# A change to a kernel

A Trainium2 kernel in raw Bass. Each change is traced through the code before it is run; then its result is given, and at the end why.

## The inputs

From the reference program:

~~~python
kernel_name = 'mk_gnn_preln_d4_gnn_r16_3c1c4b'
~~~

The reference program's inputs, by name, type and shape:

~~~text
x: float32 [3125, 128]
src: int32 [100000]
dst: int32 [100000]
edge_type_16: int32 [100000]
edge_weight: float32 [100000]
L0_gnn_W1: float32 [128, 128]
L0_gnn_a_src1: float32 [4, 32]
L0_gnn_a_dst1: float32 [4, 32]
L0_gnn_b1: float32 [128]
L0_gnn_W2: float32 [128, 128]
L0_gnn_a_src2: float32 [4, 32]
L0_gnn_a_dst2: float32 [4, 32]
L0_gnn_b2: float32 [128]
L1_gnn_weights: float32 [4, 128, 128]
L2_gnn_Wself1: float32 [128, 128]
L2_gnn_Wneigh1: float32 [128, 128]
L2_gnn_b1: float32 [128]
L2_gnn_Wself2: float32 [128, 128]
L2_gnn_Wneigh2: float32 [128, 128]
L2_gnn_b2: float32 [128]
L2_gnn_Wself3: float32 [128, 128]
L2_gnn_Wneigh3: float32 [128, 128]
L2_gnn_b3: float32 [128]
L2_gnn_Wskip1: float32 [128, 128]
L2_gnn_Wskip2: float32 [128, 128]
L2_gnn_g1: float32 [128]
L2_gnn_beta1: float32 [128]
L2_gnn_g2: float32 [128]
L2_gnn_beta2: float32 [128]
L2_gnn_g3: float32 [128]
L2_gnn_beta3: float32 [128]
L2_gnn_a1: float32 []
L2_gnn_a2: float32 []
L2_gnn_a3: float32 []
L3_gnn_edge_emb_W: float32 [16, 32]
L3_gnn_msg_W: float32 [128, 160]
L3_gnn_msg_b: float32 [128]
L3_gnn_upd_W: float32 [128, 128]
L3_gnn_upd_b: float32 [128]
L3_gnn_ln_g: float32 [128]
L3_gnn_ln_b: float32 [128]
~~~

## The kernel

This version passes the check below. Parts that the changes do not touch are left out, as marked.

~~~python
from contextlib import ExitStack
import concourse.bass as bass
from concourse import mybir
F32 = mybir.dt.float32
I32 = mybir.dt.int32
ALU = mybir.AluOpType
ACT = mybir.ActivationFunctionType
AX = mybir.AxisListType
N = 3125
D = 128
E = 100000
HEADS = 4
HC = D // HEADS
TYPES = 16
TP = 125
NT = N // TP
CH = 7
# ... lines 18 to 27 stand in the diff
    def __call__(self, ins):
        ins.then_inc(self.sem, 1)
        self.n += 1
        self.eng.wait_ge(self.sem, self.n + self.off)
def sweep(eng, n, body):
    def at(t):
        return (NT * n + t) % 3, (NT * n + t) // 3
    body(0, *at(0))
    with eng.Fori(0, 7) as i:
        for u in range(3):
            slot, turn = at(1 + u)
# ... lines 39 to 56 stand in the diff
                 out):
    with ExitStack() as ctx:
        def sb(name, shape, dt=F32):
            return ctx.enter_context(nc.sbuf_tensor(name, shape, dt))
        sems = {}
        def S(name):
            if name not in sems:
                sems[name] = ctx.enter_context(nc.semaphore(name))
            return sems[name]
        count_d = nc.dram_tensor("edge_count", [N * NP + JUNK, 1], F32).ap()
        weight_d = nc.dram_tensor("edge_weight_sum", [N * NP + JUNK, 1], F32).ap()
        count_m = count_d[0:N * NP, :].rearrange("(n d) o -> n (d o)", d=NP)
        weight_m = weight_d[0:N * NP, :].rearrange("(n d) o -> n (d o)", d=NP)
        table_d = nc.dram_tensor("message_table", [TYPES * N, D], F32).ap()
        agg_d = nc.dram_tensor("message_sum", [N + JUNK, D], F32).ap()
        fm = sb("feature_major", [128, 9 * NP])
        def arr(k):
            return fm[:, k * NP:(k + 1) * NP]
        X, Dinv, H, Sf, Df, P0, P1, P2, P3 = (arr(k) for k in range(9))
        seg = fm[0:TP, 5 * NP:9 * NP].rearrange("p (h n) -> p h n", h=HEADS)
        tiles = sb("tiles", [128, 3 * NP])
        A = [tiles[0:TP, s * NP:(s + 1) * NP] for s in range(3)]
        NM = sb("node_major", [TP, NT, D])
        hs = sb("stationary_tile", [TP, 3, D])
        edges = sb("edges", [TP, 3, EC], I32)
        srcI, dstI, typeI = (edges[:, k, :] for k in range(3))
# ... lines 83 to 92 left out
        def col(name):
            if name not in col_at:
                col_at[name] = len(col_at)
                assert len(col_at) <= 64
            return cols[:, col_at[name]:col_at[name] + 1]
        s8 = sb("s8", [TP, NT * HEADS])
        s2 = sb("s2", [TP, NT * HEADS])
# ... lines 100 to 107 stand in the diff
              for s in range(3)]
# ... lines 109 to 138 stand in the diff
        SIN = [H, Df, Sf]
        NM_ATT, NM_V, NM_S, NM_MSG, NM_LAST = [1, 2], [3, 4, 5], [6, 7, 8], 9, 10
        SEG_ALL = [HEADS * NT * (k + 1) + 3 * HEADS for k in range(2)]
        BIG = ctx.enter_context(nc.psum_tensor("BIG", [128, CH, 512], F32))
        SM = ctx.enter_context(nc.psum_tensor("SM", [128, 512], F32))
# ... lines 144 to 167 left out
        def _(sp):
# ... lines 169 to 171 left out
            for n, a in vec:
                a = a if len(a.shape) == 1 else a.rearrange("h c -> (h c)")
                sp.dma_start(col(n), a.rearrange("(p o) -> p o", o=1)).then_inc(S("params"), 16)
            for n, a in (("a1", a1), ("a2", a2), ("a3", a3)):
                sp.dma_start(col(n), a.rearrange("(o k) -> o k", o=1).to_broadcast([128, 1])).then_inc(S("params"), 16)
            sp.dma_start(msge[:, :], msgW[:, D:D + 32]).then_inc(S("params"), 16)
            sp.dma_start(msgb_row[:, :], msgb.rearrange("(o p) -> o p", o=1)).then_inc(S("params"), 16)
# ... lines 179 to 193 stand in the diff
                        sp.wait_ge(S("seg_step"), t * HEADS + (HEADS * NT * k + HEADS))
                    else:
                        sp.wait_ge(S("tile_free"), t + (NT * (k - 2) + 1))
                    sp.dma_start(A[s], matrix[bass.ds(t * TP, TP), :] if not isinstance(t, int)
                                 else matrix[t * TP:(t + 1) * TP, :]).then_inc(S(f"tile_in{s}"), 16)
                sweep(sp, k, body)
            def attention(layer):
                for q in range(CH):
                    base = 25 * (CH * layer + q)
                    def body(t, s, turn):
                        sp.wait_ge(S("w_made"), t + (base + 1))
# ... lines 205 to 210 stand in the diff
                if layer:
                    sp.wait_ge(S("attended"), 1 * CH)
                stream(count_m, k)
                k += 1
# ... lines 215 to 220 stand in the diff
            for j in range(3):
                stream(count_m, k)
                k += 1
            for j in range(TYPES):
                sp.wait_ge(S("table_made"), j + 1)
# ... lines 226 to 233 left out
        def _(pool):
            o = Order(pool, S("pool_order"))
            o(nc.gpsimd.memset(A[0], 0.0))
            pool.nop().then_inc(S("zero_tile"), 1)
            o(nc.gpsimd.memset(ones_m, 1.0))
            o(nc.gpsimd.memset(mean_m, 1.0 / D))
            for m in (ident, selA, selB, denA, denB, block_m):
                o(nc.gpsimd.memset(m, 0.0))
            o(nc.gpsimd.memset(pick[:, :, :], 0.0))
# ... lines 243 to 256 stand in the diff
                o(nc.gpsimd.memset(pick[HC * h:HC * h + 1, h, :], 1.0))
            for g, (sel, den) in enumerate(((selA, denA), (selB, denB))):
                for e in range(2):
# ... lines 260 to 313 stand in the diff
            pool.wait_ge(S("gather_index"), 1)
            gather(0, 0)
# ... lines 316 to 337 stand in the diff
            pe.nop().then_inc(S("tile_free"), 3)
            pe.nop().then_inc(S("hp_free"), 3)
            def mm(out_ap, lhsT, rhs, start=True, stop=True):
                return nc.tensor.matmul(out_ap, lhsT, rhs, start=start, stop=stop)
            def product(terms, sources_ready, done):
                for sem, v in sources_ready:
                    pe.wait_ge(S(sem), v)
                for b in range(CH):
                    for j, (w, a) in enumerate(terms):
                        last = mm(big[:, b, :], w, a[:, b * CW:(b + 1) * CW], j == 0, j == len(terms) - 1)
# ... lines 348 to 352 left out
            def to_node_major(a, ready):
                for sem, v in ready:
                    pe.wait_ge(S(sem), v)
                for t in range(NT):
                    last = nc.tensor.transpose(bigT[0:TP, t, :], a[:, t * TP:(t + 1) * TP], ident)
                last.then_inc(S("turned"), 1)
            def to_feature_major(ready):
                for sem, v in ready:
                    pe.wait_ge(S(sem), v)
# ... lines 362 to 372 stand in the diff
                    pe.wait_ge(S(f"tile_in{s}"), (turn + 1) * 16)
                    pe.wait_ge(S("hs_ready"), t + (25 * j + 1))
                    first, stop = isinstance(t, int) and t == 0, isinstance(t, int) and t == NT - 1
                    for b in range(CH):
                        last = mm(big[:, b, :], hs[:, s, :], A[s][:, b * CW:(b + 1) * CW], first, stop)
                    last.then_inc(S("tile_free"), 1)
# ... lines 379 to 382 left out
            for layer in range(2):
# ... lines 384 to 386 left out
                product([(W, H if layer == 0 else P1)], [("gat_in", 1) if layer == 0 else ("attended", CH)], "gat_h")
                product([(asel, H)], [("gat_h_copied", layer + 1), ("gat_sel", layer + 1)], "gat_s")
                product([(adel, H)], [("gat_s_copied", layer + 1)], "gat_d")
# ... lines 390 to 410 stand in the diff
                        for b in range(CH):
                            last = mm(big[:, b, :], ones_m[0:TP, :], A[s][:, b * CW:(b + 1) * CW], first, stop)
                        last.then_inc(S("deg_used"), 1)
# ... lines 414 to 443 left out
                    def body(t, s, turn):
                        pe.wait_ge(S("hp_made"), t * 2 + (2 * base + 2))
                        pe.wait_ge(S("w_made"), t + (base + 4))
                        first, stop = isinstance(t, int) and t == 0, isinstance(t, int) and t == NT - 1
                        for h in range(HEADS):
                            g, e = h // 2, h % 2
                            last = mm(BIG[:, g, 0:CW], hp[s][:, g, e * 128:(e + 1) * 128], U[s][:, h, :],
                                      first and e == 0, stop and e == 1)
                        last.then_inc(S("hp_free"), 1)
# ... lines 453 to 482 left out
            for t in range(NT):
                last = mm(bigT[0:TP, t, :], H[:, t * TP:(t + 1) * TP], asel)
            last.then_inc(S("msg_x"), 1)
            pe.wait_ge(S("nm_ready"), NM_MSG)
            for k in range(TYPES):
# ... lines 488 to 510 stand in the diff
            to_node_major(X, [("x_final", 1)])
        @block.scalar
        def _(act):
            o = Order(act, S("act_order"))
            A_ = nc.scalar.activation
# ... lines 516 to 530 left out
                def body(t, s, turn):
                    act.wait_ge(S("tile_free"), t + (NT * j + 1))
                    src_t = NM[:, t, :] if isinstance(t, int) else NM[:, bass.ds(t, 1), :].rearrange("p o n -> p (o n)")
                    A_(hs[:, s, :], src_t, ACT.Copy).then_inc(S("hs_ready"), 1)
# ... lines 535 to 537 left out
            for layer in range(2):
# ... lines 539 to 541 left out
                A_(ch(Sf), big, ACT.Copy).then_inc(S("gat_s_copied"), 1)
                act.wait_ge(S("gat_d"), layer + 1)
                A_(ch(Df), big, ACT.Copy).then_inc(S("gat_d_copied"), 1)
                turned_skip[0] += 1
                copy_nm()
# ... lines 547 to 565 stand in the diff
                    if q >= 2:
                        act.wait_ge(S("u_made"), 25 * HEADS * (CH * layer + q - 1))
                    for k in range(2):
                        for h in range(HEADS):
                            n = ((layer * CH + q) * 2 + k) * HEADS + h
                            act.wait_ge(S("row_made"), n + 1)
                            A_(rows[:, q % 2, k, h, :], BIG[0:TP, 4 + h % 2, 0:CW], ACT.Copy).then_inc(S("row_copied"), 1)
                copy_rows(0)
                for q in range(CH):
                    if q + 1 < CH:
# ... lines 576 to 581 stand in the diff
                            sc = s2[:, c:c + 1] if isinstance(t, int) else s2[:, bass.ds(c, 1)]
                            A_(U[s][:, h, :], U[s][:, h, :], ACT.Exp, bias=sc).then_inc(S("exp_made"), 1)
                    sweep(act, CH * layer + q, body)
                    act.wait_ge(S("hp_free"), base + NT + 3)
                    A_(accs[:, :, :], BIG[:, 0:2, 0:CW], ACT.Copy).then_inc(S("acc_copied"), 1)
                    act.wait_ge(S("att_scaled"), layer * CH + q + 1)
                    A_(P1[:, q * CW:(q + 1) * CW], P1[:, q * CW:(q + 1) * CW], ACT.Relu,
                       bias=col("b1") if layer == 0 else col("b2")).then_inc(S("attended"), 1)
# ... lines 590 to 617 left out
            A_(TR, bigT[0:TP, 0:TYPES, :], ACT.Copy).then_inc(S("table_types_copied"), 1)
            for k in range(TYPES):
                act.wait_ge(S("table_sum"), k + 1)
                if k >= 2:
                    act.wait_ge(S(f"table_out{k % 2}"), 16 * (k // 2))
# ... lines 623 to 645 stand in the diff
        def _(dve):
            v = nc.vector
            o = Order(dve, S("dve_order"))
            dve.nop().then_inc(S("seg_step"), 3 * HEADS)
            dve.nop().then_inc(S("w_made"), 3)
# ... lines 651 to 670 left out
            dve.wait_ge(S("params"), 16 * n_loads)
            dve.wait_ge(S("fm_turned"), 1)
# ... lines 673 to 703 stand in the diff
                o(v.tensor_scalar(adel, block_m, col("ad1" if layer == 0 else "ad2"), None, ALU.mult))
                signal("gat_sel")
                dve.wait_ge(S("turned"), 2 * layer + 1)
                o(v.tensor_copy(s1[:, :].rearrange("p (t h) -> p t h", h=HEADS),
                                bigT[0:TP, 0:NT, :].rearrange("p t (h c) -> p t h c", c=HC)[:, :, :, 0]))
                o(v.tensor_scalar(s8[:, :], s1[:, :], 0.8, None, ALU.mult))
                o(v.tensor_scalar(s2[:, :], s1[:, :], 0.2, None, ALU.mult))
# ... lines 711 to 735 stand in the diff
                    o(v.tensor_scalar(ch(Dinv), big, 1.0, None, ALU.max))
                    signal("deg_read")
                    o(v.reciprocal(Dinv, Dinv))
# ... lines 739 to 749 stand in the diff
                o(v.tensor_tensor(P0, P0, Df, ALU.add))
                o(v.scalar_tensor_tensor(P0, P0, 0.2, P0, ALU.mult, ALU.max))
                o(v.tensor_tensor(P1, Df, P0, ALU.subtract))
# ... lines 753 to 759 left out
                for q in range(CH):
                    n = CH * layer + q
                    base = NT * n
                    def logits(t, s):
                        dve.wait_ge(S("hp_free"), t + (base + 1))
                        for h in range(HEADS):
                            c = t * HEADS + h
                            sc = s8[:, c:c + 1] if isinstance(t, int) else s8[:, bass.ds(c, 1)]
                            v.scalar_tensor_tensor(U[s][:, h, :], rows[:, q % 2, 0, h, :], sc, rows[:, q % 2, 1, h, :],
                                                   ALU.add, ALU.max).then_inc(S("u_made"), 1)
                    def body(t, s, turn):
                        if not (isinstance(t, int) and t == NT - 1):
# ... lines 772 to 779 stand in the diff
                    cut = slice(q * CW, (q + 1) * CW)
                    dve.wait_ge(S("att_placed"), n + 1)
                    o(v.tensor_tensor(P2[:, cut], P3[:, cut], H[:, cut], ALU.mult))
# ... lines 783 to 816 left out
            for j in range(3):
# ... lines 818 to 831 left out
                o(v.tensor_scalar(P3, P2, 0.0, col(f"a{j + 1}"), ALU.min, ALU.mult))
                o(v.scalar_tensor_tensor((Sf, Df, P2)[j], P2, 0.0, P3, ALU.max, ALU.add))
                signal("sage_prev")
# ... lines 835 to 843 stand in the diff
            dve.wait_ge(S("table_types_copied"), 1)
            for k in range(TYPES):
                if k >= 2:
# ... lines 847 to 853 stand in the diff
            signal("agg_scaled")
            dve.wait_ge(S("upd_out"), 1)
            o(v.scalar_tensor_tensor(ch(P1), big, col("updb"), ch(H), ALU.add, ALU.add))
# ... lines 857 to 884 left out
~~~

## The check

Each version is built for the chip and then run in the instruction-level simulator with its race detector on. The run must end, and the outputs must be finite and agree with the reference within bounds. A version can fail by a data race, a semaphore race, a deadlock, NaN or inf, wrong values, a read of memory that it has not written, or a refusal by the build. The simulator fills memory that was never written with NaN and refuses most reads of bytes that still belong to an earlier tile.

## Change 1, to the kernel above

~~~diff
--- before.py
+++ after.py
@@ -18,10 +18,11 @@
 CW = 448
 NP = CH * CW
 EC = E // TP
-NPAIR = EC // 2
-JUNK = 2 * TP
-ABSENT = -1e30
-assert TP * NT == N and NP >= N and EC % 4 == 0 and NT == 1 + 3 * 7 + 3
+G = 4
+STEPS = EC // G
+JUNK = G * TP
+ABSENT = 1e30
+assert TP * NT == N and NP >= N and STEPS * G == EC and STEPS % 2 == 0 and NT == 1 + 3 * 7 + 3
 class Order:
     def __init__(self, eng, sem):
         self.eng, self.sem, self.n, self.off = eng, sem, 0, 0
@@ -39,18 +40,20 @@
             body(i * 3 + (1 + u), slot, i + turn)
     for t in range(22, NT):
         body(t, *at(t))
-def pairs(eng, body, order=None, steps=0):
+def steps(eng, body, order=None, ordered=0):
     body(0, 0, True)
     body(1, 1, True)
     start = order.n if order else 0
-    with eng.Fori(1, NPAIR // 2) as i:
+    with eng.Fori(1, STEPS // 2) as i:
         for u in range(2):
             if order:
-                order.off = (i - 1) * (2 * steps)
+                order.off = (i - 1) * (2 * ordered)
             body(i * 2 + u, u, False)
     if order:
-        assert order.n == start + 2 * steps
-        order.n, order.off = start + 2 * steps * (NPAIR // 2 - 1), 0
+        assert order.n == start + 2 * ordered
+        order.n, order.off = start + 2 * ordered * (STEPS // 2 - 1), 0
+def group(i):
+    return slice(G * i, G * i + G) if isinstance(i, int) else bass.ds(i * G, G)
 def graph_layers(nc, x, src, dst, etype, eweight, W1, as1, ad1, b1, W2, as2, ad2, b2, LW,
                  Wself1, Wneigh1, sb1, Wself2, Wneigh2, sb2, Wself3, Wneigh3, sb3, Wskip1, Wskip2,
                  g1, beta1, g2, beta2, g3, beta3, a1, a2, a3, embW, msgW, msgb, updW, updb, lng, lnb,
@@ -100,8 +103,9 @@
         s1 = sb("s1", [TP, NT * HEADS])
         smax = sb("smax", [TP, NT, HEADS])
         ident, mean_m, ones_m, block_m = mat("ident"), mat("mean"), mat("ones"), mat("block")
-        junk_i = sb("junk_i", [TP, 4], I32)
-        junk_f = sb("junk_f", [TP, 4])
+        zeros = sb("zeros", [TP, 512])[:, :]
+        junk_i = sb("junk_i", [TP, 2 * G], I32)
+        junk_f = sb("junk_f", [TP, 2 * G])
         U = [tiles[0:TP, s * 1792:(s + 1) * 1792].rearrange("p (h n) -> p h n", h=HEADS) for s in range(3)]
         B = [tiles[0:TP, 5376 + s * CW:5376 + (s + 1) * CW] for s in range(3)]
         hp = [tiles[0:TP, 6720 + s * 512:6720 + (s + 1) * 512].rearrange("p (g n) -> p g n", g=2)
@@ -109,30 +113,30 @@
         smaxD = tiles[0:TP, 0:NT * D]
         accs = tiles[:, 8256:8256 + 2 * CW].rearrange("p (g n) -> p g n", g=2)
         rows = fm[0:TP, 3 * NP:3 * NP + 4 * 1792].rearrange("p (s k h n) -> p s k h n", s=2, k=2, h=HEADS)
-        e0 = 5 * NP
-        keyF = fm[0:TP, e0:e0 + EC]
-        junkD = fm[0:TP, e0 + EC:e0 + 2 * EC]
-        wF = fm[0:TP, e0 + 2 * EC:e0 + 3 * EC]
-        e1 = e0 + 3 * EC
-        eq = fm[0:TP, e1:e1 + 1000].rearrange("p (s a n) -> p s a n", s=2, a=2)
-        eqo = fm[0:TP, e1 + 1000:e1 + 1250]
-        msg = fm[0:TP, e1 + 1280:e1 + 1280 + 512].rearrange("p (s a n) -> p s a n", s=2, a=2)
-        summed = fm[0:TP, e1 + 1792:e1 + 1792 + 512].rearrange("p (s a n) -> p s a n", s=2, a=2)
-        gidx = fm[0:TP, e1 + 2304:e1 + 2304 + EC + 4].bitcast(I32)
-        keyW = fm[0:TP, e1 + 3112:e1 + 3112 + EC]
-        junkW = fm[0:TP, e1 + 3912:e1 + 3912 + EC]
-        earlier = sb("earlier", [TP, 2, 2 * TP])
-        ks = sb("key_slot", [TP, 2, 2])
-        ws = sb("value_slot", [TP, 2, 2, 2])
-        vs = sb("sum_slot", [TP, 2, 2, 2])
-        dup = sb("repeats", [TP, 2, 2])
-        jk = sb("junk_step", [TP, 2, 2])
-        idx = sb("target", [TP, 2, 2], I32)
-        jkw = sb("junk_step_w", [TP, 2, 2])
-        idxw = sb("target_w", [TP, 2, 2], I32)
-        gs = sb("gather_index", [TP, 2, 2], I32)
+        e0, ecp = 5 * NP, EC + 2 * G
+        keyF, junkD, wF, keyW, junkW = (fm[0:TP, e0 + k * ecp:e0 + (k + 1) * ecp] for k in range(5))
+        gidx = wF.bitcast(I32)
+        e1 = e0 + 5 * ecp
+        eq = fm[0:TP, e1:e1 + 4000].rearrange("p (s b n) -> p s b n", s=2, b=G)
+        eq_diagonal = [fm[0:TP, e1 + 2000 * s:e1 + 2000 * s + 2500].rearrange("p (b n) -> p b n", n=(G + 1) * TP)[:, :, 0:TP]
+                       for s in range(2)]
+        eqd = fm[0:TP, e1 + 4500:e1 + 5500].rearrange("p (s b n) -> p s b n", s=2, b=G)
+        assert e1 + 5500 <= 9 * NP
+        later = sb("later", [TP, TP])
+        ks = sb("key_slot", [TP, 2, G])
+        ws = sb("value_slot", [TP, 2, G, 2])
+        vs = sb("count_slot", [TP, 2, G])
+        jk = sb("junk_step", [TP, 2, G])
+        idx = sb("target", [TP, 2, G], I32)
+        gs = sb("gather_index", [TP, 2, G], I32)
+        wsum = sb("weight_sums", [TP, EC])
+        widx = sb("weight_targets", [TP, EC], I32)
+        wvs = sb("weight_slot", [TP, 2, G])
+        wis = sb("weight_target_slot", [TP, 2, G], I32)
         TR = fm[0:TP, 3 * NP:3 * NP + TYPES * D].rearrange("p (k n) -> p k n", k=TYPES)
         tab = [tiles[0:TP, s * NT * D:(s + 1) * NT * D].rearrange("p (t n) -> p t n", t=NT) for s in range(2)]
+        msg, summed = (tiles[0:TP, s * 1024:(s + 1) * 1024].rearrange("p (s b n) -> p s b n", s=2, b=G)
+                       for s in (0, 1))
         LN = [(X, Sf, Df, Df), (X, P2, P3, P3), (X, P2, P3, P3), (P1, P2, P3, P3), (P1, P2, P3, P3),
               (P1, P2, P3, P3), (X, P2, P3, P3), (P1, P2, P3, P3)]
         V = [H, Sf, Df, P0]
@@ -179,15 +183,14 @@
             sp.dma_start(emb[:, :], embW).then_inc(S("params"), 16)
             for k, a in enumerate((src, dst, etype)):
                 sp.dma_start(edges[:, k, :], a.rearrange("(p c) -> p c", p=TP)).then_inc(S("params"), 16)
-            sp.dma_start(wF, eweight.rearrange("(p c) -> p c", p=TP)).then_inc(S("weights_loaded"), 16)
+            sp.dma_start(wF[:, 0:EC], eweight.rearrange("(p c) -> p c", p=TP)).then_inc(S("weights_loaded"), 16)
             sp.wait_ge(S("zero_tile"), 1)
-            with sp.Fori(0, NT) as t:
-                sp.dma_start(count_m[bass.ds(t * TP, TP), :], A[0]).then_inc(S("cleared"), 16)
-                sp.dma_start(weight_m[bass.ds(t * TP, TP), :], A[0]).then_inc(S("cleared"), 16)
-            for m in (count_d, weight_d):
-                sp.dma_start(m[N * NP:, :].rearrange("(p o) n -> p (o n)", p=TP), A[0][:, 0:2]).then_inc(S("cleared"), 16)
+            for m, flat, sem in ((count_m, count_d, "count_cleared"), (weight_m, weight_d, "weight_cleared")):
+                with sp.Fori(0, NT) as t:
+                    sp.dma_start(m[bass.ds(t * TP, TP), :], A[0]).then_inc(S(sem), 16)
+                sp.dma_start(flat[N * NP:, :].rearrange("(p o) n -> p (o n)", p=TP), A[0][:, 0:G]).then_inc(S(sem), 16)
             for k in range(0, (N + JUNK) // TP):
-                sp.dma_start(agg_d[k * TP:(k + 1) * TP, :], A[0][:, 0:D]).then_inc(S("cleared"), 16)
+                sp.dma_start(agg_d[k * TP:(k + 1) * TP, :], A[0][:, 0:D]).then_inc(S("sums_cleared"), 16)
             def stream(matrix, k):
                 def body(t, s, turn):
                     if k < 2:
@@ -205,6 +208,8 @@
                         rows_t = bass.ds(t * TP, TP) if not isinstance(t, int) else slice(t * TP, (t + 1) * TP)
                         sp.dma_start(B[s], count_m[rows_t, q * CW:(q + 1) * CW]).then_inc(S(f"block_in{s}"), 16)
                     sweep(sp, CH * layer + q, body)
+            sp.wait_ge(S("weight_cleared"), 16 * (NT + 1))
+            sp.wait_ge(S("sums_cleared"), 16 * ((N + JUNK) // TP))
             sp.wait_ge(S("count_done"), 1)
             k = 0
             for layer in range(2):
@@ -215,6 +220,7 @@
                 sp.wait_ge(S("seg_step"), SEG_ALL[layer])
                 attention(layer)
             sp.wait_ge(S("attended"), 2 * CH)
+            sp.wait_ge(S("weights_added"), 16 * EC)
             for j in range(3):
                 stream(weight_m, k)
                 k += 1
@@ -243,14 +249,13 @@
             o(nc.gpsimd.memset(X[:, N:NP], 0.0))
             o(nc.gpsimd.memset(ws[:, :, :, :], 1.0))
             o(nc.gpsimd.memset(col("eps5"), 1e-5))
-            o(nc.gpsimd.memset(earlier[:, :, :], 1.0))
-            o(nc.gpsimd.memset(earlier[:, 0, TP:2 * TP], 0.0))
+            o(nc.gpsimd.memset(col("absent"), ABSENT))
+            o(nc.gpsimd.memset(zeros, 0.0))
+            o(nc.gpsimd.memset(later[:, :], 1.0))
             o(nc.gpsimd.affine_select(out=ident, in_=ident, compare_op=ALU.not_equal, fill=1.0,
                                       base=0, pattern=[[-1, 128]], channel_multiplier=1))
-            for a in range(2):
-                cut = earlier[:, a, a * TP:(a + 1) * TP]
-                o(nc.gpsimd.affine_select(out=cut, in_=cut, compare_op=ALU.is_gt, fill=0.0, base=0,
-                                          pattern=[[-1, TP]], channel_multiplier=1))
+            o(nc.gpsimd.affine_select(out=later[:, :], in_=later[:, :], compare_op=ALU.is_gt, fill=0.0, base=0,
+                                      pattern=[[1, TP]], channel_multiplier=-1))
             for h in range(HEADS):
                 r = slice(HC * h, HC * (h + 1))
                 o(nc.gpsimd.memset(block_m[r, r], 1.0))
@@ -260,54 +265,42 @@
                     f = slice(64 * g + HC * e, 64 * g + HC * e + HC)
                     o(nc.gpsimd.tensor_copy(sel[64 * e:64 * e + HC, f], ident[64 * e:64 * e + HC, 64 * e:64 * e + HC]))
                     o(nc.gpsimd.memset(den[64 * e + HC:64 * e + HC + 1, f], 1.0))
-            o(nc.gpsimd.iota(junk_i[:, 0:2], pattern=[[TP, 2]], base=N * NP, channel_multiplier=1))
-            o(nc.gpsimd.iota(junk_i[:, 2:4], pattern=[[TP, 2]], base=N, channel_multiplier=1))
+            o(nc.gpsimd.iota(junk_i[:, 0:G], pattern=[[TP, G]], base=N * NP, channel_multiplier=1))
+            o(nc.gpsimd.iota(junk_i[:, G:2 * G], pattern=[[TP, G]], base=N, channel_multiplier=1))
             pool.nop().then_inc(S("consts_made"), 1)
-            pool.wait_ge(S("cleared"), 16 * (2 * NT + 2 + (N + JUNK) // TP))
+            pool.wait_ge(S("count_cleared"), 16 * (NT + 1))
             def scatter(i, s, first):
                 pool.wait_ge(S("edge_index"), i + 1)
                 pool.wait_ge(S("edge_sums"), i + 1)
-                for m, to, c, sem in ((weight_d, idxw, 0, "weights_added"), (count_d, idx, 1, "counts_added")):
-                    if not (first and s == 0):
-                        pool.wait_ge(S(sem), i * 32)
-                    pool.nop(nofuse=True)
-                    for a in range(2):
-                        nc.gpsimd.indirect_dma_start(
-                            out=m, out_offset=bass.IndirectOffsetOnAxis(ap=to[:, s, a:a + 1], axis=0),
-                            in_=vs[:, s, a, c:c + 1], in_offset=None, bounds_check=N * NP + JUNK - 1,
-                            compute_op=ALU.add).then_inc(S(sem), 16)
-            pairs(pool, scatter)
-            pool.wait_ge(S("counts_added"), 32 * NPAIR)
-            pool.wait_ge(S("weights_added"), 32 * NPAIR)
+                if not (first and s == 0):
+                    pool.wait_ge(S("counts_added"), i * (16 * G))
+                pool.nop(nofuse=True)
+                for a in range(G):
+                    nc.gpsimd.indirect_dma_start(
+                        out=count_d, out_offset=bass.IndirectOffsetOnAxis(ap=idx[:, s, a:a + 1], axis=0),
+                        in_=vs[:, s, a:a + 1], in_offset=None, bounds_check=N * NP + JUNK - 1,
+                        compute_op=ALU.add).then_inc(S("counts_added"), 16)
+            steps(pool, scatter)
+            pool.wait_ge(S("counts_added"), 16 * EC)
             pool.nop().then_inc(S("count_done"), 1)
-            for layer in range(2):
-                def body(t, s, turn):
-                    pool.wait_ge(S(f"tile_in{s}"), (turn + 1) * 16)
-                    if layer == 0:
-                        pool.wait_ge(S("deg_used"), t + 1)
-                    pool.nop(nofuse=True)
-                    nc.gpsimd.tensor_scalar(A[s], A[s], 0.5, ABSENT, ALU.is_lt, ALU.mult).then_inc(S("mask_made"), 1)
-                sweep(pool, layer, body)
-                pool.wait_ge(S("seg_step"), SEG_ALL[layer])
-                for s in range(3):
-                    o(nc.gpsimd.memset(hp[s], 0.0))
-                    for e in range(2):
-                        o(nc.gpsimd.memset(hp[s][:, :, 192 * e + HC:192 * e + HC + 1], 1.0))
-                pool.wait_ge(S("nm_ready"), NM_ATT[layer])
-                for q in range(CH):
-                    base = 25 * (CH * layer + q)
-                    def body(t, s, turn):
-                        pool.wait_ge(S("hp_free"), t + (base + 1))
-                        pool.nop(nofuse=True)
-                        t_nm = NM[:, t, :] if isinstance(t, int) else NM[:, bass.ds(t, 1), :].rearrange("p o n -> p (o n)")
-                        v = t_nm.rearrange("p (g e n) -> p g e n", g=2, e=2)
-                        for e in range(2):
-                            nc.gpsimd.tensor_copy(hp[s][:, :, 192 * e:192 * e + HC], v[:, :, e, :]).then_inc(S("hp_made"), 1)
-                    sweep(pool, CH * layer + q, body)
+            pool.wait_ge(S("weight_cleared"), 16 * (NT + 1))
+            def scatter_weights(i, s, first):
+                o(nc.gpsimd.tensor_copy(wvs[:, s, :], wsum[:, group(i)]))
+                o(nc.gpsimd.tensor_copy(wis[:, s, :], widx[:, group(i)]))
+                if not (first and s == 0):
+                    pool.wait_ge(S("weights_added"), i * (16 * G))
+                pool.nop(nofuse=True)
+                for a in range(G):
+                    nc.gpsimd.indirect_dma_start(
+                        out=weight_d, out_offset=bass.IndirectOffsetOnAxis(ap=wis[:, s, a:a + 1], axis=0),
+                        in_=wvs[:, s, a:a + 1], in_offset=None, bounds_check=N * NP + JUNK - 1,
+                        compute_op=ALU.add).then_inc(S("weights_added"), 16)
+            steps(pool, scatter_weights, o, 2)
+            pool.wait_ge(S("sums_cleared"), 16 * ((N + JUNK) // TP))
             pool.wait_ge(S("table_out0"), 16 * (TYPES // 2))
             pool.wait_ge(S("table_out1"), 16 * (TYPES // 2))
             def gather(i, s):
-                for a in range(2):
+                for a in range(G):
                     nc.gpsimd.indirect_dma_start(
                         out=msg[:, s, a, :], out_offset=None, in_=table_d,
                         in_offset=bass.IndirectOffsetOnAxis(ap=gs[:, s, a:a + 1], axis=0)).then_inc(S(f"gathered{s}"), 16)
@@ -316,22 +309,22 @@
             def messages(i, s, first):
                 pool.wait_ge(S("gather_index"), i + 2)
                 if not (first and s == 0):
-                    pool.wait_ge(S("msg_used"), i)
+                    pool.wait_ge(S("msg_summed"), i)
                 pool.nop(nofuse=True)
                 gather(i + 1, 1 - s)
                 pool.wait_ge(S("msg_index"), i + 1)
                 pool.wait_ge(S("msg_sums"), i + 1)
                 if not (first and s == 0):
-                    pool.wait_ge(S("messages_added"), i * 32)
+                    pool.wait_ge(S("messages_added"), i * (16 * G))
                 pool.nop(nofuse=True)
-                for a in range(2):
+                for a in range(G):
                     nc.gpsimd.indirect_dma_start(
                         out=agg_d, out_offset=bass.IndirectOffsetOnAxis(ap=idx[:, s, a:a + 1], axis=0),
                         in_=summed[:, s, a, :], in_offset=None, bounds_check=N + JUNK - 1,
                         compute_op=ALU.add).then_inc(S("messages_added"), 16)
-            pairs(pool, messages)
-            pool.wait_ge(S("messages_added"), 32 * NPAIR)
-            pool.wait_ge(S("gathered0"), 32 * (NPAIR // 2 + 1))
+            steps(pool, messages)
+            pool.wait_ge(S("messages_added"), 16 * EC)
+            pool.wait_ge(S("gathered0"), 16 * G * (STEPS // 2 + 1))
             pool.nop().then_inc(S("messages_done"), 1)
         @block.tensor
         def _(pe):
@@ -362,11 +355,26 @@
                 for t in range(NT):
                     last = nc.tensor.transpose(BIG[:, t // 4, (t % 4) * TP:(t % 4 + 1) * TP], NM[:, t, :], ident[0:TP, 0:TP])
                 last.then_inc(S("fm_turned"), 1)
-            def keys_to_rows(s):
-                for a in range(2):
-                    last = nc.tensor.transpose(SM[0:TP, a * TP:(a + 1) * TP],
+            def key_rows(i, s, loaded, done):
+                pe.wait_ge(S(loaded), i + 1)
+                for a in range(G):
+                    last = nc.tensor.transpose(BIG[0:TP, s, a * TP:(a + 1) * TP],
                                                ks[:, s, a:a + 1].to_broadcast([TP, TP]), ident[0:TP, 0:TP])
-                return last
+                last.then_inc(S(done), 1)
+            def edge_sums(i, s, first, eq_done, read, value, width, done):
+                pe.wait_ge(S(eq_done), i * (G + 1) + (G + 1))
+                if not first:
+                    for sem in read:
+                        pe.wait_ge(S(sem), i - 1)
+                for a in range(G):
+                    for b in range(G):
+                        mm(BIG[0:TP, 2 + s, a * width:(a + 1) * width], eq[:, s, b, a * TP:(a + 1) * TP], value(s, b),
+                           b == 0, b == G - 1)
+                for a in range(G):
+                    for b in range(a):
+                        mm(BIG[0:TP, 4 + s, a:a + 1], eq[:, s, b, a * TP:(a + 1) * TP], ones_m[0:TP, 0:1], b == 0, False)
+                    last = mm(BIG[0:TP, 4 + s, a:a + 1], eqd[:, s, a, :], ones_m[0:TP, 0:1], a == 0, True)
+                last.then_inc(S(done), 1)
             def aggregate(j):
                 k = 2 + j
                 def body(t, s, turn):
@@ -390,21 +398,16 @@
                 to_node_major(Sf, [("gat_d_copied", layer + 1)])
                 to_node_major(H, [("s_cols", layer + 1)])
                 if layer == 0:
+                    pe.wait_ge(S("nm_ready"), NM_ATT[0])
+                    key_rows(0, 0, "edge_slot", "edge_rows")
                     def build(i, s, first):
-                        pe.wait_ge(S("edge_slot"), i * 2 + 2)
-                        if not (first and s == 0):
-                            pe.wait_ge(S("edge_eq"), i * 2)
-                        keys_to_rows(s).then_inc(S("key_rows"), 1)
-                        pe.wait_ge(S("edge_eq"), i * 2 + 2)
-                        if not (first and s == 0):
-                            pe.wait_ge(S("edge_sums"), i)
-                        for a in range(2):
-                            for b in range(2):
-                                last = mm(SM[0:TP, 256 + 2 * a:258 + 2 * a], eq[:, s, b, a * TP:(a + 1) * TP],
-                                          ws[:, s, b, :], b == 0, b == 1)
-                        last.then_inc(S("edge_summed"), 1)
-                    pairs(pe, build)
-                    pe.wait_ge(S("nm_ready"), NM_ATT[0])
+                        key_rows(i + 1, 1 - s, "edge_slot", "edge_rows")
+                        edge_sums(i, s, first, "edge_eq", ("edge_sums", "edge_index"), lambda s, b: ws[:, s, b, :],
+                                  2, "edge_summed")
+                    steps(pe, build)
+                    pe.wait_ge(S("edge_index"), STEPS)
+                    pe.wait_ge(S("edge_sums"), STEPS)
+                    pe.wait_ge(S("edge_eq"), (G + 1) * (STEPS + 1))
                     def degree(t, s, turn):
                         pe.wait_ge(S(f"tile_in{s}"), (turn + 1) * 16)
                         first, stop = isinstance(t, int) and t == 0, isinstance(t, int) and t == NT - 1
@@ -488,23 +491,17 @@
                 mm(bigT[0:TP, k, :], embT[:, k:k + 1].to_broadcast([32, TP]), weT[:, :], True, False)
                 last = mm(bigT[0:TP, k, :], ones_m[0:1, 0:TP], msgb_row[:, :], False, True)
             last.then_inc(S("msg_t"), 1)
+            pe.wait_ge(S("table_types_copied"), 1)
+            key_rows(0, 0, "msg_slot", "msg_rows")
             def messages(i, s, first):
-                pe.wait_ge(S("msg_slot"), i + 1)
-                if not (first and s == 0):
-                    pe.wait_ge(S("msg_eq"), i * 2)
-                keys_to_rows(s).then_inc(S("dst_rows"), 1)
-                pe.wait_ge(S("msg_eq"), i * 2 + 2)
-                pe.wait_ge(S(f"gathered{s}"), i * 16 + (32 - 16 * s))
-                if not (first and s == 0):
-                    pe.wait_ge(S("msg_sums"), i)
-                for a in range(2):
-                    for b in range(2):
-                        last = mm(BIG[0:TP, 0, a * 128:(a + 1) * 128], eq[:, s, b, a * TP:(a + 1) * TP], msg[:, s, b, :],
-                                  b == 0, b == 1)
-                last.then_inc(S("msg_used"), 1)
-            pe.wait_ge(S("table_types_copied"), 1)
-            pairs(pe, messages)
-            pe.wait_ge(S("msg_sums"), NPAIR)
+                key_rows(i + 1, 1 - s, "msg_slot", "msg_rows")
+                pe.wait_ge(S(f"gathered{s}"), i * (8 * G) + (16 * G - 8 * G * s))
+                edge_sums(i, s, first, "msg_eq", ("msg_sums", "msg_index"), lambda s, b: msg[:, s, b, :],
+                          D, "msg_summed")
+            steps(pe, messages)
+            pe.wait_ge(S("msg_sums"), STEPS)
+            pe.wait_ge(S("msg_index"), STEPS)
+            pe.wait_ge(S("msg_eq"), (G + 1) * (STEPS + 1))
             to_feature_major([("agg_loaded", 16)])
             product([(adel, P0)], [("agg_scaled", 1)], "upd_out")
             layer_norm(7)
@@ -547,19 +544,34 @@
                 if layer == 0:
                     act.wait_ge(S("weights_loaded"), 16)
                     act.wait_ge(S("keys_made"), 1)
+                    def load(i, s):
+                        A_(ws[:, s, :, 0], wF[:, group(i)], ACT.Copy).then_inc(S("edge_value"), 1)
+                        act.wait_ge(S("edge_value"), i + 1)
+                        A_(ks[:, s, :], keyF[:, group(i)], ACT.Copy).then_inc(S("edge_slot"), 1)
+                    load(0, 0)
+                    load(1, 1)
                     def build(i, s, first):
-                        if not first:
-                            act.wait_ge(S("edge_index"), i - 1)
-                            act.wait_ge(S("edge_summed"), i - 1)
-                        at = slice(2 * i, 2 * i + 2) if isinstance(i, int) else bass.ds(i * 2, 2)
-                        A_(ks[:, s, :], keyF[:, at], ACT.Copy).then_inc(S("edge_slot"), 1)
-                        A_(ws[:, s, :, 0], wF[:, at], ACT.Copy).then_inc(S("edge_slot"), 1)
                         act.wait_ge(S("edge_summed"), i + 1)
                         if not first:
-                            act.wait_ge(S("counts_added"), i * 32 - 32)
-                            act.wait_ge(S("weights_added"), i * 32 - 32)
-                        A_(vs[:, s, :, :], SM[0:TP, 256:260].rearrange("p (a c) -> p a c", a=2), ACT.Copy).then_inc(S("edge_sums"), 1)
-                    pairs(act, build)
+                            act.wait_ge(S("counts_added"), i * (16 * G) - 16 * G)
+                        sums = BIG[0:TP, 2 + s, 0:2 * G].rearrange("p (a c) -> p a c", c=2)
+                        A_(wsum[:, group(i)], sums[:, :, 0], ACT.Copy).then_inc(S("weight_sum"), 1)
+                        act.wait_ge(S("weight_sum"), i + 1)
+                        A_(vs[:, s, :], sums[:, :, 1], ACT.Copy).then_inc(S("edge_sums"), 1)
+                        act.wait_ge(S("edge_index"), i + 1)
+                        load(i + 2, s)
+                    steps(act, build)
+                def mask(t, s, turn):
+                    act.wait_ge(S(f"tile_in{s}"), (turn + 1) * 16)
+                    if layer == 0:
+                        act.wait_ge(S("deg_used"), t + 1)
+                    A_(A[s], A[s], ACT.Relu, bias=col("absent")[0:TP, :], scale=-ABSENT).then_inc(S("mask_made"), 1)
+                sweep(act, layer, mask)
+                act.wait_ge(S("seg_step"), SEG_ALL[layer])
+                for s in range(3):
+                    o(A_(hp[s], zeros.rearrange("p (g n) -> p g n", g=2), ACT.Copy))
+                    for e in range(2):
+                        o(A_(hp[s][:, :, 192 * e + HC:192 * e + HC + 1], ones_m[0:TP, 0:2].unsqueeze(2), ACT.Copy))
                 act.wait_ge(S("self_logit"), layer + 1)
                 A_(P3, P3, ACT.Exp).then_inc(S("self_weight"), 1)
                 def copy_rows(q):
@@ -576,6 +588,11 @@
                         copy_rows(q + 1)
                     base = 25 * (CH * layer + q)
                     def body(t, s, turn):
+                        act.wait_ge(S("hp_free"), t + (base + 1))
+                        t_nm = NM[:, t, :] if isinstance(t, int) else NM[:, bass.ds(t, 1), :].rearrange("p o n -> p (o n)")
+                        heads = t_nm.rearrange("p (g e n) -> p g e n", g=2, e=2)
+                        for e in range(2):
+                            A_(hp[s][:, :, 192 * e:192 * e + HC], heads[:, :, e, :], ACT.Copy).then_inc(S("hp_made"), 1)
                         for h in range(HEADS):
                             act.wait_ge(S("u_made"), t * HEADS + (HEADS * base + h + 1))
                             c = t * HEADS + h
@@ -623,23 +640,23 @@
                 A_(tab[k % 2], tab[k % 2], ACT.Relu).then_inc(S("table_made"), 1)
             act.wait_ge(S("dst_made"), 1)
             def index_slot(i, s):
-                at = slice(2 * i, 2 * i + 2) if isinstance(i, int) else bass.ds(i * 2, 2)
-                A_(gs[:, s, :], gidx[:, at], ACT.Copy).then_inc(S("gather_index"), 1)
+                A_(gs[:, s, :], gidx[:, group(i)], ACT.Copy).then_inc(S("gather_index"), 1)
             index_slot(0, 0)
             index_slot(1, 1)
+            def load_key(i, s):
+                A_(ks[:, s, :], keyF[:, group(i)], ACT.Copy).then_inc(S("msg_slot"), 1)
+            load_key(0, 0)
+            load_key(1, 1)
             def messages(i, s, first):
+                act.wait_ge(S(f"gathered{s}"), i * (8 * G) + (16 * G - 8 * G * s))
+                index_slot(i + 2, s)
+                act.wait_ge(S("msg_summed"), i + 1)
                 if not first:
-                    act.wait_ge(S("msg_index"), i - 1)
-                at = slice(2 * i, 2 * i + 2) if isinstance(i, int) else bass.ds(i * 2, 2)
-                A_(ks[:, s, :], keyF[:, at], ACT.Copy).then_inc(S("msg_slot"), 1)
-                act.wait_ge(S(f"gathered{s}"), i * 16 + (32 - 16 * s))
-                index_slot(i + 2, s)
-                act.wait_ge(S("msg_used"), i + 1)
-                if not first:
-                    act.wait_ge(S("messages_added"), i * 32 - 32)
-                A_(summed[:, s, :, :], BIG[0:TP, 0, 0:2 * D].rearrange("p (a n) -> p a n", a=2),
-                   ACT.Copy).then_inc(S("msg_sums"), 1)
-            pairs(act, messages)
+                    act.wait_ge(S("messages_added"), i * (16 * G) - 16 * G)
+                A_(summed[:, s, :, :], BIG[0:TP, 2 + s, :].rearrange("p (a n) -> p a n", a=G), ACT.Copy).then_inc(S("msg_sums"), 1)
+                act.wait_ge(S("msg_index"), i + 1)
+                load_key(i + 2, s)
+            steps(act, messages)
             layer_norm(7)
             copy_nm()
         @block.vector
@@ -673,31 +690,33 @@
             from_turned(None, X, None)
             layer_norm(0, H)
             signal("gat_in")
-            def edge_steps(rows, used, index_ready, eq_done, writers, weights=False):
+            def edge_steps(rows, summed_up, index_ready, eq_done, written, weights):
+                def equal(i, s, reused):
+                    dve.wait_ge(S(rows), i + 1)
+                    if reused:
+                        dve.wait_ge(S(summed_up), i - 1)
+                    for b in range(G):
+                        v.tensor_scalar(eq[:, s, b, :], BIG[0:TP, s, 0:G * TP], ks[:, s, b:b + 1], None,
+                                        ALU.is_equal).then_inc(S(eq_done), 1)
+                    dve.wait_ge(S(eq_done), i * (G + 1) + G)
+                    v.tensor_tensor(eqd[:, s, :, :], eq_diagonal[s], later[:, :].unsqueeze(1).to_broadcast([TP, G, TP]),
+                                    ALU.mult).then_inc(S(eq_done), 1)
                 def body(i, s, first):
-                    dve.wait_ge(S(rows), i + 1)
+                    equal(i + 1, 1 - s, not (first and s == 0))
+                    dve.wait_ge(S(summed_up), i + 1)
+                    repeats = BIG[0:TP, 4 + s, 0:G]
+                    o(v.scalar_tensor_tensor(jk[:, s, :], repeats, 1.0, junkD[:, group(i)], ALU.min, ALU.mult))
+                    if weights:
+                        o(v.scalar_tensor_tensor(junkW[:, group(i)], repeats, 1.0, junkW[:, group(i)], ALU.min, ALU.mult))
+                        o(v.tensor_tensor(widx[:, group(i)], junkW[:, group(i)], keyW[:, group(i)], ALU.add))
                     if not first:
-                        dve.wait_ge(S(used), i - 1)
-                    for a in range(2):
-                        v.tensor_scalar(eq[:, s, a, :], SM[0:TP, 0:2 * TP], ks[:, s, a:a + 1], None,
-                                        ALU.is_equal).then_inc(S(eq_done), 1)
-                    dve.wait_ge(S(eq_done), i * 2 + 2)
-                    at = slice(2 * i, 2 * i + 2) if isinstance(i, int) else bass.ds(i * 2, 2)
-                    for a in range(2):
-                        o(v.tensor_tensor_reduce(eqo, eq[:, s, a, :], earlier[:, a, :], 1.0, 0.0, ALU.mult, ALU.add,
-                                                 dup[:, s, a:a + 1]))
-                    o(v.scalar_tensor_tensor(jk[:, s, :], dup[:, s, :], 1.0, junkD[:, at], ALU.min, ALU.mult))
-                    if not first:
-                        for w in writers:
-                            dve.wait_ge(S(w), i * 32 - 32)
-                    if weights:
-                        o(v.scalar_tensor_tensor(jkw[:, s, :], dup[:, s, :], 1.0, junkW[:, at], ALU.min, ALU.mult))
-                        o(v.tensor_tensor(idxw[:, s, :], jkw[:, s, :], keyW[:, at], ALU.add))
+                        dve.wait_ge(S(written), i * (16 * G) - 16 * G)
                     v.tensor_tensor(idx[:, s, :], jk[:, s, :], ks[:, s, :], ALU.add).then_inc(S(index_ready), 1)
-                pairs(dve, body, o, 5 if weights else 3)
+                equal(0, 0, False)
+                steps(dve, body, o, 3 if weights else 1)
             def junk_steps(at, junk=junkD, key=keyF):
-                for a in range(2):
-                    cut = slice(a, EC, 2)
+                for a in range(G):
+                    cut = slice(a, EC, G)
                     o(v.tensor_scalar(junk[:, cut], key[:, cut], -1.0, junk_f[:, at + a:at + a + 1], ALU.mult, ALU.add))
             for layer in range(2):
                 o(v.tensor_scalar(asel, block_m, col("as1" if layer == 0 else "as2"), None, ALU.mult))
@@ -711,25 +730,29 @@
                 signal("s_cols")
                 if layer == 0:
                     o(v.tensor_copy(junk_f[:, :], junk_i[:, :]))
-                    o(v.tensor_copy(keyF, dstI))
-                    o(v.scalar_tensor_tensor(keyF, srcI, float(NP), keyF, ALU.mult, ALU.add))
+                    dve.wait_ge(S("weights_loaded"), 16)
+                    for a in (keyF, wF):
+                        o(v.memset(a[:, EC:], 0.0))
+                    o(v.tensor_copy(keyF[:, 0:EC], dstI))
+                    o(v.scalar_tensor_tensor(keyF[:, 0:EC], srcI, float(NP), keyF[:, 0:EC], ALU.mult, ALU.add))
                     junk_steps(0)
-                    o(v.tensor_copy(keyW, srcI))
-                    o(v.scalar_tensor_tensor(keyW, dstI, float(NP), keyW, ALU.mult, ALU.add))
+                    o(v.tensor_copy(keyW[:, 0:EC], srcI))
+                    o(v.scalar_tensor_tensor(keyW[:, 0:EC], dstI, float(NP), keyW[:, 0:EC], ALU.mult, ALU.add))
                     junk_steps(0, junkW, keyW)
                     signal("keys_made")
-                    edge_steps("key_rows", "edge_summed", "edge_index", "edge_eq", ("weights_added", "counts_added"), True)
+                    edge_steps("edge_rows", "edge_summed", "edge_index", "edge_eq", "counts_added", True)
+                    dve.wait_ge(S("edge_slot"), STEPS + 2)
                     dve.wait_ge(S("count_done"), 1)
                 def body(t, s, turn):
                     dve.wait_ge(S("mask_made"), t + (NT * layer + 1))
                     for h in range(HEADS):
                         if isinstance(t, int) and t == 0:
-                            v.tensor_scalar(seg[:, h, :], A[s], s1[:, h:h + 1], None, ALU.add).then_inc(S("seg_step"), 1)
+                            v.tensor_scalar(seg[:, h, :], A[s], s1[:, h:h + 1], None, ALU.subtract).then_inc(S("seg_step"), 1)
                             continue
                         c = t * HEADS + h
                         sc = s1[:, c:c + 1] if isinstance(t, int) else s1[:, bass.ds(c, 1)]
                         dve.wait_ge(S("seg_step"), t * HEADS + (HEADS * NT * layer + h + 1 - HEADS + 3 * HEADS))
-                        v.scalar_tensor_tensor(seg[:, h, :], A[s], sc, seg[:, h, :], ALU.add, ALU.max).then_inc(S("seg_step"), 1)
+                        v.scalar_tensor_tensor(seg[:, h, :], A[s], sc, seg[:, h, :], ALU.subtract, ALU.min).then_inc(S("seg_step"), 1)
                 sweep(dve, layer, body)
                 if layer == 0:
                     dve.wait_ge(S("deg_used"), NT)
@@ -739,11 +762,11 @@
                 for t in range(NT):
                     dve.wait_ge(S("seg_turned"), NT * layer + t + 1)
                     v.tensor_reduce(smax[:, t, :], BIG[0:TP, t % CH, 0:HEADS * TP].rearrange("p (h n) -> p h n", h=HEADS),
-                                    AX.X, ALU.max).then_inc(S("smax_made"), 1)
+                                    AX.X, ALU.min).then_inc(S("smax_made"), 1)
                 dve.wait_ge(S("smax_made"), NT * (layer + 1))
-                v.tensor_copy(smaxD.rearrange("p (n c) -> p n c", c=HC),
-                              smax[:, :, :].rearrange("p t h -> p (t h)").unsqueeze(2).to_broadcast([TP, NT * HEADS, HC])
-                              ).then_inc(S("smax_spread"), 1)
+                v.tensor_scalar(smaxD.rearrange("p (n c) -> p n c", c=HC),
+                                smax[:, :, :].rearrange("p t h -> p (t h)").unsqueeze(2).to_broadcast([TP, NT * HEADS, HC]),
+                                -1.0, None, ALU.mult).then_inc(S("smax_spread"), 1)
                 dve.wait_ge(S("smax_turned"), layer + 1)
                 from_turned(ALU.max, P0, Sf)
                 o(v.tensor_copy(P0[:, N:NP], Sf[:, N:NP]))
@@ -772,8 +795,8 @@
                             logits(t + 1, (s + 1) % 3)
                         dve.wait_ge(S("exp_made"), t * HEADS + (HEADS * base + HEADS))
                         dve.wait_ge(S(f"block_in{s}"), (turn + 1) * 16)
-                        v.tensor_tensor(U[s], U[s], B[s].unsqueeze(1).to_broadcast([TP, HEADS, CW]),
-                                        ALU.mult).then_inc(S("w_made"), 1)
+                        v.scalar_tensor_tensor(U[s], U[s], 1.0, B[s].unsqueeze(1).to_broadcast([TP, HEADS, CW]),
+                                               ALU.min, ALU.mult).then_inc(S("w_made"), 1)
                     dve.wait_ge(S("row_copied"), 2 * HEADS * (n + 1))
                     logits(0, base % 3)
                     sweep(dve, n, body)
@@ -835,9 +858,10 @@
             o(v.tensor_tensor(X, X, P2, ALU.add))
             layer_norm(6, H)
             signal("h3_ready")
-            o(v.tensor_copy(keyF, dstI))
-            junk_steps(2)
-            o(v.memset(gidx[:, EC:EC + 4], 0))
+            o(v.tensor_copy(keyF[:, 0:EC], dstI))
+            o(v.memset(keyF[:, EC:], 0.0))
+            junk_steps(G)
+            o(v.memset(gidx[:, EC:], 0))
             o(v.scalar_tensor_tensor(gidx[:, 0:EC], typeI, float(N), srcI, ALU.mult, ALU.add))
             signal("dst_made")
             dve.wait_ge(S("nm_ready"), NM_MSG)
@@ -847,7 +871,8 @@
                     dve.wait_ge(S(f"table_out{k % 2}"), 16 * (k // 2))
                 v.tensor_tensor(tab[k % 2], NM[:, :, :], TR[:, k, :].unsqueeze(1).to_broadcast([TP, NT, D]),
                                 ALU.add).then_inc(S("table_sum"), 1)
-            edge_steps("dst_rows", "msg_used", "msg_index", "msg_eq", ("messages_added",))
+            edge_steps("msg_rows", "msg_summed", "msg_index", "msg_eq", "messages_added", False)
+            dve.wait_ge(S("msg_slot"), STEPS + 2)
             dve.wait_ge(S("fm_turned"), 2)
             from_turned(ALU.mult, P0, Dinv)
             o(v.memset(P0[:, N:NP], 0.0))
~~~

### Trace

1. The hunks in order.
 - Constants: `G = 4`, `STEPS = EC // G`, `JUNK = G * TP`, `ABSENT` turns positive; `pairs` becomes `steps`, and `group` is new.
 - SBUF: `zeros`, `later`, `wsum`, `widx`, `wvs`, `wis` are new; the edge buffers in `fm` are laid out again; `msg` and `summed` move into `tiles`.
 - SP: `cleared` splits into `count_cleared`, `weight_cleared`, `sums_cleared`; a `weights_added` wait comes before the weight streams.
 - Pool: the weight scatter follows the counts; mask and `hp` work leaves it.
 - PE: key rows in BIG banks 0/1, sums in 2/3, repeats in 4/5.
 - ACT: loads, sums, mask, `hp`.
 - DVE: pipelined `equal`, min instead of max in the segment pass, a cap of 1.0 on U.

2. Sizes. EC = 800, STEPS = 200, JUNK = 500, (N+JUNK)/TP = 29. The tail clear is 125 x 4, matching `A[0][:, 0:G]`. NP = 3136, e0 = 15680, ecp = 808, e1 = 19720, e1+5500 = 25220 <= 28224. `group(201)` ends at 808, inside the padding, and both keyF and wF are set to zero from EC on. New SBUF is roughly 2048 + 500 + 6400 bytes, less the removed `earlier` and slots; the large printed tensors come to about 176 KB and the remaining matrices are 512 bytes each, so space looks adequate, though the total includes unseen lines.

3. Diagonal view. eq of slot s is b*500 + a*125; a = b gives 625b, which is the (G+1)*TP pitch. The slot 1 view ends at 4500, where `eqd` starts. `later` keeps n - p > 0, so column n counts partitions p < n; with `for b in range(a)` this counts exactly the earlier edges of the batch. Only the first of equal keys keeps its target; the others get junk `p + TP*a`, which is unique within a step. The four concurrent accumulating DMAs therefore name distinct rows. The Trainium skill warns that repeated indices lose addends; the dedup spans all four columns.

4. PSUM groups. In bank 4+s, a = 0 is one `start=True` product; a = 1 starts at b = 0 and ends with `eqd`, `start=False`. A start clears bits of the whole bank but not data, as the Trainium skill states, and every earlier group there is already finished. Key rows occupy 500 columns, message sums 4*128 = 512: one bank each.

5. Is bank reuse ordered? `key_rows(i + 1, 1 - s)` overwrites step i-1's rows; PE's previous `edge_sums` waited for `(i-1)*5+5`, after that step's `equal`. Sums of step i wait `edge_sums` and `edge_index` >= i-1, so ACT's and DVE's reads of step i-2 are over. ACT reads bank 2+s, DVE 4+s, PE writes the other slot. No two engines meet in a bank.

6. Does the pipeline stall? Step 0: ACT preloads 0 and 1; PE makes rows 0 then 1; DVE does `equal(0)`, `equal(1)`; PE sums at eq 5; ACT and DVE finish and step 2 is loaded after `edge_index` 1. Middle, i = 100: rows 101 need slot count 102, supplied by ACT's body 99 after `edge_index` 100, which DVE signals after `equal(100)`, needing rows count 101 from PE's body 99. Last, i = 199: rows 200 need 201, loaded in body 198. ACT ends at 202 loads, which DVE awaits. No cycle.

7. Slots. `vs` and `idx` wait `i*64 - 64`, all of steps 0..i-2. `jk` is rewritten before that wait; is its old read over? DVE first waits `edge_summed` i+1, and PE issued those sums only after `edge_index` >= i-1. ws of slot s is rewritten after `edge_summed` i+1. Order counts are 3 and 1 in DVE, 2 in Pool, matching the calls.

8. Weights. Pool has waited `edge_sums` and `edge_index` up to 200, and wsum and widx are completed before those increments. wvs is overwritten at step i after step i-1 waited `(i-1)*64`, covering the DMA of step i-2. The totals 16*EC = 12800 equal 200*4*16. SP waits for it before `stream(weight_m, k)`. Int copies of targets stay below 2^24 (9.8 million).

9. `fm` handover. After the build, DVE writes seg over keyF, wF, eq and eqd. `edge_slot` 202 covers ACT's reads (ws loads are waited by `edge_value`). Is the last unused eqd write over? PE waits `edge_eq` 5*201 before degree; `mask_made` needs `deg_used`. Ordered.

10. Mask. Relu(-1e30*c + 1e30) gives 1e30 for c = 0, 0 for c >= 1. seg = min(mask - s1) is minus the old maximum, and `-1.0` at smaxD restores it. The mask waits `tile_in` and, in layer 0, `deg_used`. Capping U at 1.0 affects non-edges, whose count multiplies to zero; edge terms are at most 1 up to rounding.

11. hp on ACT. The `zeros` view is [125,2,256], and the ones view [125,2,1] matches. `seg_step` frees A[2] beneath. Body t waits `hp_free` t+base+1 with 3 preloaded, so tile t-3 is consumed; PE waits for both `hp_made` increments. It cannot block the exps, because tile t-3 does not need tile t.

12. Removed wait: Pool's `nm_ready` before reading NM. Does ACT read its own NM write too soon? Layer 0: PE waits `NM_ATT[0]` before `key_rows`, and ACT later depends on `edge_summed`. Layer 1: PE's wait is not printed. However, the segment transposes overwrite the BIG banks that the NM copy reads, so the passing kernel needed an order there; ACT's `self_logit` wait follows those transposes through smax. The suspicion is small.

13. Messages. msg and summed lie on tab[0]; Pool waits `table_out0` and `table_out1` at 128 before the first gather, and ACT writes summed only after `msg_summed`. The gathered0 total 64*101 counts gathers 0,2..200. PE's wait for i = 1 is 32+64-32 = 64; for i = 2, 128. `gather(i+1)` waits `msg_summed` i, freeing slot 1-s. gs is refilled after its gather lands. The pad indices are 0, a valid row.

14. At the end DVE overwrites P0, where gidx now lies. `index_slot(201)` is followed on ACT by `load_key(201)`, whose `msg_slot` 202 DVE awaits; the Trainium skill calls ScalarE's queue strict FIFO, and whole-step waits lie between the two. PE also waits `msg_sums`, `msg_index` and `msg_eq` before BIG is reused. eq reaches into P2 and P3, whose LN use ends before `h3_ready`.

15. Weighing: no fault was found. The riskiest new access is ACT's NM read in layer 1, closed by the chain through `self_logit`; next is the P0 overwrite, closed by `dve.wait_ge(S("msg_slot"), STEPS + 2)`. The remaining risk is in a race through unseen lines. The forecast is a pass.

Verdict before the run: it passes the check (chance of passing: 77 in 100).

### Result

The version passed the check.

## Why change 1 passed

A near version failed with a data race:

~~~text
RaceCondition: Single-core race (core 0)
WRITE(feature_major) without proper synchronization with prior op READ(feature_major) which is Activation instruction #3928, but this WRITE is only synchronized with Activation instructions through #3927.
Prior Instruction I-9408 : ACT Activation out=[dt.float32@key_slot_set+4:[[8, 125], [1, 4]]] in=[dt.float32@feature_major_set:R[Activation_tmp_9406][[28224, 125], [1, 4]], 0, 1, 0] func=ActivationFunctionType.Copy  update:S[msg_slot]++1
[cut]
~~~

From that version to this one:

~~~diff
--- before.py
+++ after.py
@@ -742,4 +742,5 @@
                     signal("keys_made")
                     edge_steps("edge_rows", "edge_summed", "edge_index", "edge_eq", "counts_added", True)
+                    dve.wait_ge(S("edge_slot"), STEPS + 2)
                     dve.wait_ge(S("count_done"), 1)
                 def body(t, s, turn):
@@ -872,4 +873,5 @@
                                 ALU.add).then_inc(S("table_sum"), 1)
             edge_steps("msg_rows", "msg_summed", "msg_index", "msg_eq", "messages_added", False)
+            dve.wait_ge(S("msg_slot"), STEPS + 2)
             dve.wait_ge(S("fm_turned"), 2)
             from_turned(ALU.mult, P0, Dinv)
~~~

The place most easily broken is the end of the message loop. `keyF` starts at `e0 = 5*NP`, so it lies inside P0, and DVE's `from_turned(ALU.mult, P0, Dinv)` overwrites it. ACT's last body (i = 199) runs the `msg_sums` copy, then `load_key(201, 1)`, which reads that padding group although no step uses it.

DVE's other route to ACT is PE's `pe.wait_ge(S("msg_sums"), STEPS)`, then `fm_turned`. That covers ACT only through the `msg_sums` copy, not the load after it. `dve.wait_ge(S("msg_slot"), STEPS + 2)` closes the gap: 2 + 200 loads make 202.

The near version lacks it. Its message names the read: an ACT Copy from `feature_major` into `key_slot_set+4` (slot 1) with `S[msg_slot]++1`, synchronized only through #3927 while the read is #3928. The writer's instruction is not named; the P0 write is the likely one, and #3927 is likely the `msg_sums` copy.

The rule comes from the message: a write needs an ordering with every earlier read of those bytes.

The other added line, on `edge_slot`, also counts 202. There the DVE segment sweep also waits `mask_made`, which ACT raises after its last load, so that line may be redundant; its removal alone is not run.

The trace in hindsight. Step 14 decided it, naming the `msg_slot` wait; step 15 quotes the line. It argues from `gidx`, whose last read precedes the last `msg_sums` copy; the exposed read was `load_key(201)` of `keyF`, also in P0.

False: step 14, "eq reaches into P2 and P3". `eq` spans 19720 to 23720, so it lies in P1 and P2; only `eqd` (24220 to 25220) reaches P3.

Step 12 rests on left-out lines: PE's layer 1 wait is unprinted, and the overlap of the segment transposes with the NM copy's banks is a guess. The simulator pass settles that doubt for the checker, and step 2's space doubt for the build; it shows nothing about the chip.

To carry over. When a loop prefetches with compute instructions past its last step, check that the final unused load is covered before another engine reuses its source bytes, for example by a wait on it, on a later compute instruction of the loading engine or on an explicit drain of that engine; a wait on the preceding instruction of that engine does not cover it.
